# A change to a kernel

A Trainium2 kernel in Tile for eight cores. Each change is traced through the code before it is run; then its result is given, and at the end why.

## The inputs

From the reference program:

~~~python
kernel_name = 'mk_macaron_d1_jaxref_r4_72aa84'
~~~

The reference program's inputs, by name, type and shape, before any split over the cores:

~~~text
L0_attn_x: bfloat16 [8, 512, 512]
L0_attn_W_q: bfloat16 [512, 512]
L0_attn_W_k: bfloat16 [512, 128]
L0_attn_W_v: bfloat16 [512, 128]
L0_attn_W_o: bfloat16 [512, 512]
L0_ffn_w_gate: bfloat16 [512, 2048]
L0_ffn_w_up: bfloat16 [512, 2048]
L0_ffn_w_down: bfloat16 [2048, 512]
~~~

## The kernel

This version passes the check below.

~~~python
import numpy as np
import concourse.bass as bass
from concourse import mybir
BF = mybir.dt.bfloat16
F16 = mybir.dt.float16
F32 = mybir.dt.float32
I16 = mybir.dt.int16
U16 = mybir.dt.uint16
Alu = mybir.AluOpType
Act = mybir.ActivationFunctionType
AX = mybir.AxisListType.X
D, S, I = 512, 512, 2048
EPS = 1e-5
def input_shard_spec():
    return {"L0_attn_x": (("core_a", "core_b", "hbm"), None, None)}
def _tables():
    half = 16
    freqs = 1.0 / 10000.0 ** (np.arange(half, dtype=np.float32) / half)
    ang = np.arange(S, dtype=np.float32)[:, None] * freqs[None, :]
    cos, sin = np.cos(ang).astype(np.float32), np.sin(ang).astype(np.float32)
    c = np.zeros((32, S), np.float32)
    s = np.zeros((32, S), np.float32)
    c[0::2], c[1::2] = cos.T, cos.T
    s[0::2], s[1::2] = -sin.T, sin.T
    swap = np.zeros((128, 128), np.float32)
    for i in range(128):
        swap[i, i ^ 1] = 1.0
    r = np.float32(32.0 ** -0.25)
    return np.tile(c, (4, 1)) * r, np.tile(s, (4, 1)) * r, swap, np.eye(128, dtype=np.float32)
def kernel(tc, ins, outs):
    nc = tc.nc
    x_in = ins["L0_attn_x"]
    out = outs[0]
    V, A, G, PE = nc.vector, nc.scalar, nc.gpsimd, nc.tensor
    const = tc.sbuf_pool(name="const", bufs=1)
    work = tc.sbuf_pool(name="work", bufs=2)
    psum = tc.psum_pool(name="psum", bufs=1)
    with const as cp, work as wp, psum as pp:
        head = tc.manual_schedule()
        head.__enter__()
        xb = [cp.tile([128, D], BF, name=f"xb{t}") for t in range(4)]
        xr = x_in[0].rearrange("(t p) d -> t p d", p=128)
        ctab, stab, swapm, eye = _tables()
        ident = cp.tile([128, 128], F16, name="ident")
        swp = cp.tile([128, 128], F16, name="swp")
        cos_t = cp.tile([128, S], F16, name="cos_t")
        sin_t = cp.tile([128, S], F16, name="sin_t")
        wg = [cp.tile([128, 4, 512], BF, name=f"wg{b}") for b in range(4)]
        wu = [cp.tile([128, 4, 512], BF, name=f"wu{b}") for b in range(4)]
        wd = [cp.tile([128, 4, 512], BF, name=f"wd{b}") for b in range(4)]
        wq = cp.tile([128, 4, 512], BF, name="wq")
        wk = cp.tile([128, 4, 128], BF, name="wk")
        wv = cp.tile([128, 4, 128], BF, name="wv")
        wo = cp.tile([128, 4, 512], BF, name="wo")
        gr = ins["L0_ffn_w_gate"].rearrange("(k p) i -> p k i", p=128)
        ur = ins["L0_ffn_w_up"].rearrange("(k p) i -> p k i", p=128)
        dr = ins["L0_ffn_w_down"].rearrange("(b p j) h -> b p j h", p=128, j=4)
        def ld_g(e, b):
            e.dma_start(out=wg[b][:], in_=gr[:, :, b * 512:(b + 1) * 512])
        def ld_u(e, b):
            e.dma_start(out=wu[b][:], in_=ur[:, :, b * 512:(b + 1) * 512])
        def ld_d(e, b):
            e.dma_start(out=wd[b][:], in_=dr[b])
        def ld_w(e, dst, name):
            e.dma_start(out=dst[:], in_=ins[name].rearrange("(k p) i -> p k i", p=128))
        sy, sc = nc.sync, nc.scalar
        sy.dma_start(out=xb[0][:], in_=xr[0])
        sc.dma_start(out=xb[1][:], in_=xr[1])
        G.dma_start(out=ident[:], in_=nc.inline_tensor(eye, name="eye_c")[:, :])
        ld_g(sy, 0)
        ld_u(sc, 0)
        sy.dma_start(out=xb[2][:], in_=xr[2])
        sy.dma_start(out=xb[3][:], in_=xr[3])
        ld_g(sy, 1)
        ld_u(sy, 1)
        ld_d(sy, 0)
        ld_g(sy, 2)
        ld_u(sy, 2)
        ld_d(sy, 1)
        ld_g(sy, 3)
        ld_u(sy, 3)
        ld_d(sy, 2)
        ld_d(sy, 3)
        ld_w(sy, wk, "L0_attn_W_k")
        ld_w(sy, wq, "L0_attn_W_q")
        ld_w(sy, wv, "L0_attn_W_v")
        ld_w(sy, wo, "L0_attn_W_o")
        G.dma_start(out=swp[:], in_=nc.inline_tensor(swapm, name="swap_c")[:, :])
        G.dma_start(out=cos_t[:], in_=nc.inline_tensor(ctab, name="cos_c")[:, :])
        G.dma_start(out=sin_t[:], in_=nc.inline_tensor(stab, name="sin_c")[:, :])
        two_eye = cp.tile([128, 128], BF, name="two_eye")
        G.dma_start(out=two_eye[:], in_=nc.inline_tensor(2.0 * eye, name="eye2_c")[:, :])
        nhalf = cp.tile([128, 1], F32, name="nhalf")
        G.memset(nhalf[:], -0.5)
        warm = cp.tile([128, 1], F32, name="warm")
        A.activation(warm[:], nhalf[:], Act.Silu)
        vv = cp.tile([128, 4, 4, 33], F16, name="vv")
        turn = [0]
        def bank(tag="sa"):
            return pp.tile([128, 512], F32, name="sa", tag="sa", bufs=6)
        def bank2():
            turn[0] = (turn[0] + 1) % 3
            tag = "sb" if turn[0] == 0 else "sa"
            return [bank(tag), bank(tag)]
        def acc_tile(i, shape):
            return pp.tile(shape, F32, name=f"acc{i}", tag=f"acc{i}", bufs=1)
        def ln_stats(src):
            st = wp.tile([128, 6], F32, name="bnst", tag="bnst", bufs=3)
            V.bn_stats(st[:], src)
            return src, st
        def ln_rstd(sv):
            src, st = sv
            mv = wp.tile([128, 2], F32, name="bnmv", tag="bnmv", bufs=3)
            rs = wp.tile([128, 2], F32, name="bnrs", tag="bnrs", bufs=3)
            V.bn_aggr(mv[:], st[:])
            V.tensor_scalar(rs[:, 0:1], mv[:, 1:2], EPS, None, Alu.add)
            G.tensor_tensor(rs[:, 1:2], rs[:, 0:1], nhalf[:], Alu.pow)
            return src, mv, rs
        def ln_norm(sv):
            src, mv, rs = sv
            xn = wp.tile([128, D], F16, name="xn", tag="xn", bufs=3)
            V.tensor_scalar(xn[:], src, mv[:, 0:1], rs[:, 1:2], Alu.subtract, Alu.mult)
            return xn
        def ln_a(*srcs, eps=EPS):
            st = [ln_stats(x)[1] for x in srcs]
            mv = wp.tile([128, 2, 2], F32, name="bnmv2", tag="bnmv2", bufs=2)
            rs = wp.tile([128, 2, 2], F32, name="bnrs2", tag="bnrs2", bufs=2)
            for i in range(2):
                V.bn_aggr(mv[:, i, :], st[i][:])
            V.tensor_scalar(rs[:, 0, :], mv[:, :, 1], eps, None, Alu.add)
            G.tensor_tensor(rs[:, 1, :], rs[:, 0, :], nhalf[:].to_broadcast([128, 2]), Alu.pow)
            return [ln_norm((x, mv[:, i, :], rs[:, :, i])) for i, x in enumerate(srcs)]
        def t_tile(tag="sa"):
            return pp.tile([128, 4, 128], F16, name="tp", tag="sa" if tag == "sb" else tag, bufs=1 if tag == "acc0" else 6)
        def ln_b(xn, dstT, t, tag="sa"):
            tp = t_tile(tag)
            for k in range(4):
                PE.transpose(tp[:, k, :], xn[:, k * 128:(k + 1) * 128], ident[:])
            A.copy(dstT[:, :, t * 128:(t + 1) * 128], tp[:])
        class Ffn:
            def __init__(self, xT, c0, n, tanh=False):
                self.xT, self.c0, self.n, self.tanh = xT, c0, n, tanh
                self.s, self.hs = {}, {}
            def mm(self, ps, w, b, j0, js):
                n = self.n
                lw = w[b][:].rearrange("p k (c j) -> p k j c", j=4)
                for j in js:
                    for k in range(4):
                        PE.matmul(ps[:, j * n:(j + 1) * n], lhsT=lw[:, k, j0 + j, :],
                                  rhs=self.xT[:, k, self.c0:self.c0 + n], start=(k == 0), stop=(k == 3))
            def gu(self, b):
                n, J = self.n, 512 // self.n
                s16 = wp.tile([128, 4, n], F16, name="s16", tag="s16", bufs=3)
                u16 = wp.tile([128, 4, n], F16, name="u16", tag="u16", bufs=2)
                for j0 in range(0, 4, J):
                    gp, up = bank2()
                    self.mm(gp, wg, b, j0, range(J))
                    A.activation(s16[:, j0:j0 + J, :], gp[:].rearrange("p (j n) -> p j n", j=J), Act.Silu)
                    self.mm(up, wu, b, j0, range(J))
                    A.copy(u16[:, j0:j0 + J, :], up[:].rearrange("p (j n) -> p j n", j=J))
                self.s[b] = s16, u16
            def gu_steps(self, b):
                n = self.n
                s16 = wp.tile([128, 4, n], F16, name="s16", tag="s16", bufs=3)
                u16 = wp.tile([128, 4, n], F16, name="u16", tag="u16", bufs=2)
                self.s[b] = s16, u16
                gp = bank("sb")
                gv = gp[:].rearrange("p (j n) -> p j n", j=4)
                self.mm(gp, wg, b, 0, (0, 1))
                yield 1
                self.mm(gp, wg, b, 0, (2, 3))
                if self.tanh:
                    t16 = wp.tile([128, 4, n], F16, name="t16", tag="t16", bufs=1)
                    g16 = wp.tile([128, 4, n], F16, name="g16", tag="g16", bufs=1)
                    self.t16 = t16
                    A.activation(t16[:], gv, Act.Tanh, scale=0.5)
                    A.copy(g16[:], gv)
                    V.tensor_scalar(t16[:], t16[:], 1.0, None, Alu.add)
                    G.tensor_tensor(t16[:], t16[:], g16[:], Alu.mult)
                else:
                    A.activation(s16[:], gv, Act.Silu)
                yield 1
                up = bank("sb")
                self.mm(up, wu, b, 0, (0, 1))
                yield 1
                self.mm(up, wu, b, 0, (2, 3))
                A.copy(u16[:], up[:].rearrange("p (j n) -> p j n", j=4))
                if self.tanh:
                    G.tensor_tensor(s16[:], t16[:], u16[:], Alu.mult)
                yield 1
            def sp(self, b, hmul=None):
                for _ in self.sp_steps(b, hmul):
                    pass
            def sp_steps(self, b, hmul=None):
                n = self.n
                s16, u16 = self.s.pop(b)
                if self.tanh:
                    h = s16
                else:
                    h = wp.tile([128, 4, n], F16, name="h", tag="h", bufs=2)
                    V.tensor_tensor(h[:], s16[:], u16[:], Alu.mult)
                ab = wp.tile([128, 7, n], F16, name="ab", tag="ab", bufs=2)
                V.tensor_single_scalar(ab[:, 0:4, :].bitcast(U16), h[:].bitcast(U16), 0x7FFF, Alu.bitwise_and)
                V.tensor_scalar(ab[:, 4:7, :].bitcast(I16), ab[:, 0:3, :].bitcast(I16), 1, None, Alu.add)
                yield 1
                mx = wp.tile([128, 2, 2, n], F16, name="mx", tag="mx", bufs=1)
                V.tensor_tensor(mx[:, 0], ab[:, 2:5:2, :], ab[:, 3:6:2, :], Alu.max)
                V.tensor_tensor(mx[:, 1], ab[:, 2:5:2, :], ab[:, 3:6:2, :], Alu.min)
                yield 1
                th = wp.tile([128, 2, 2, n], F16, name="th", tag="th", bufs=1)
                a0 = ab[:, 1:5, :]
                pr = bass.AP(a0.tensor, a0.offset, [list(a0.ap[0]), [2 * n, 2], [3 * n, 2], [1, n]])
                def bc(i):
                    return mx[:, i].unsqueeze(2).to_broadcast([128, 2, 2, n])
                V.tensor_tensor(th[:], pr, bc(0), Alu.min)
                yield 1
                V.tensor_tensor(th[:], th[:], bc(1), Alu.max)
                mk = wp.tile([128, 4, n], F16, name="mk", tag="mk", bufs=2)
                V.tensor_tensor(mk[:], ab[:, 0:4, :], th[:].rearrange("p a b n -> p (a b) n"), Alu.is_ge)
                hs = wp.tile([128, 4, n], F16, name="hs", tag="hs", bufs=4)
                (hmul or G).tensor_tensor(hs[:], mk[:], h[:], Alu.mult)
                self.hs[b] = hs
                yield 1
            def dn(self, b, accs, res=None):
                hs = self.hs.pop(b)
                for tt, acc in enumerate(accs):
                    if b == 0 and res is not None:
                        PE.matmul(acc[:], lhsT=two_eye[:], rhs=res[tt][:], start=True, stop=False)
                    for j in range(4):
                        PE.matmul(acc[:], lhsT=hs[:, j, tt * 128:(tt + 1) * 128], rhs=wd[b][:, j, :],
                                  start=(b == 0 and j == 0 and res is None), stop=(b == 3 and j == 3))
        x1 = [cp.tile([128, D], F16, name=f"x1_{t}") for t in range(4)]
        x2 = [cp.tile([128, D], F32, name=f"x2_{t}") for t in range(4)]
        xT1 = cp.tile([128, 4, S], F16, name="xT1")
        xT2 = cp.tile([128, 4, S], F16, name="xT2")
        xT3 = xT1
        qT = [cp.tile([128, S], F16, name=f"qT{m}") for m in range(4)]
        kz = [cp.tile([128, S], F16, name=f"kz{g}") for g in range(4)]
        def rope_proj(dst, lw, c0):
            n = 256
            ps = bank()
            for k in range(4):
                PE.matmul(ps[:, 0:n], lhsT=lw(k), rhs=xT2[:, k, c0:c0 + n], start=(k == 0), stop=(k == 3))
            q16 = wp.tile([128, n], F16, name="q16", tag="q16", bufs=4)
            A.copy(q16[:], ps[:, 0:n])
            return q16, dst, c0
        def rope_fin(st):
            q16, dst, c0 = st
            n = 256
            ps = bank("sb")
            PE.matmul(ps[:, 0:n], lhsT=swp[:], rhs=q16[:], start=True, stop=True)
            t1 = wp.tile([128, n], F16, name="t1", tag="t1", bufs=2)
            t2 = wp.tile([128, n], F16, name="t2", tag="t2", bufs=2)
            G.tensor_tensor(t1[:], q16[:], cos_t[:, c0:c0 + n], Alu.mult)
            if dst is None and c0 > 0:
                V.tensor_tensor(t2[:], ps[:, 0:n], sin_t[:, c0:c0 + n], Alu.mult)
                for g in range(4):
                    r = slice(32 * g, 32 * g + 32)
                    V.tensor_tensor(kz[g][r, c0:c0 + n], t1[r, :], t2[r, :], Alu.add)
                return
            A.copy(t2[:], ps[:, 0:n])
            G.tensor_tensor(t2[:], t2[:], sin_t[:, c0:c0 + n], Alu.mult)
            if dst is None:
                G.tensor_tensor(t2[:], t2[:], t1[:], Alu.add)
                for g in range(4):
                    r = slice(32 * g, 32 * g + 32)
                    A.copy(kz[g][r, c0:c0 + n], t2[r, :])
            else:
                G.tensor_tensor(dst[:, c0:c0 + n], t1[:], t2[:], Alu.add)
        def k_proj(half):
            return rope_proj(None, lambda k: wk[:, k, :], half * 256)
        def q_proj(half, m):
            return rope_proj(qT[m], lambda k: wq[:, k, m * 128:(m + 1) * 128], half * 256)
        def v_proj(t):
            ps = bank()
            for k in range(4):
                PE.matmul(ps[:, 0:128], lhsT=xT2[:, k, t * 128:(t + 1) * 128], rhs=wv[:, k, :], start=(k == 0), stop=(k == 3))
            A.copy(vv[:, t, :, 0:32], ps[:, 0:128].rearrange("p (g d) -> p g d", g=4))
        def two():
            return [acc_tile(i, [128, 512]) for i in range(2)]
        def emit1(t0, acc):
            for i in range(2):
                V.scalar_tensor_tensor(x1[t0 + i][:], acc[i][:], 0.5, xb[t0 + i][:], Alu.mult, Alu.add)
            return ln_a(x1[t0][:], x1[t0 + 1][:])
        fa, fb = Ffn(xT1, 0, 256), Ffn(xT1, 256, 256)
        xn = ln_a(xb[0][:], xb[1][:])
        for t in range(2):
            ln_b(xn[t], xT1, t)
        fa.gu(0)
        xn = ln_a(xb[2][:], xb[3][:])
        for g in range(4):
            G.memset(kz[g][:], 0.0)
        G.memset(vv[:], 1.0)
        head.__exit__(None, None, None)
        fa.sp(0)
        for t in range(2):
            ln_b(xn[t], xT1, 2 + t)
        fa.gu(1)
        fa.sp(1)
        fa.gu(2)
        acc = two()
        fa.dn(0, acc)
        fa.sp(2)
        fa.gu(3)
        fa.dn(1, acc)
        fa.sp(3)
        fb.gu(0)
        fa.dn(2, acc)
        fb.sp(0)
        fb.gu(1)
        fa.dn(3, acc)
        xn = emit1(0, acc)
        fb.sp(1)
        fb.gu(2)
        acc = two()
        fb.dn(0, acc, xb[2:4])
        fb.sp(2)
        fb.gu(3)
        A.activation(warm[:], fb.s[3][0][:, 3, 255:256], Act.Exp)
        fb.dn(1, acc)
        for t in range(2):
            ln_b(xn[t], xT2, t)
        fb.sp(3, V)
        kp = k_proj(0)
        qp = [q_proj(0, m) for m in range(2)]
        fb.dn(2, acc)
        rope_fin(kp)
        v_proj(0)
        v_proj(1)
        with tc.manual_schedule(engines={mybir.EngineType.DVE, mybir.EngineType.Pool, mybir.EngineType.PE}):
            fb.dn(3, acc)
            xn = ln_a(acc[0][:], acc[1][:], eps=4.0 * EPS)
            for i in range(2):
                A.activation(x1[2 + i][:], acc[i][:], Act.Copy, scale=0.5)
            rope_fin(qp[0])
            rope_fin(qp[1])
            for t in range(2):
                ln_b(xn[t], xT2, 2 + t)
            kp = k_proj(1)
            v_proj(2)
            rope_fin(kp)
            v_proj(3)
        pend, av, o16 = {}, {}, {}
        cur = {}
        GROUP = 99
        def score(t, m, g):
            if g == 0:
                cur["p"] = wp.tile([128, 4, 512], F16, name="p16", tag="p16", bufs=3)
                cur["n"] = wp.tile([128, 4], F32, name="nm", tag="nm", bufs=4)
            p16, nm = cur["p"], cur["n"]
            tok = slice(t * 128, (t + 1) * 128)
            if 4 * t + m < GROUP:
                ps = bank()
                PE.matmul(ps[:], lhsT=qT[m][:, tok], rhs=kz[g][:], start=True, stop=True)
            else:
                if g == 0:
                    cur["s"] = [bank() for _ in range(4)]
                    for i in range(4):
                        r = slice(32 * i, 32 * i + 32)
                        PE.matmul(cur["s"][i][:], lhsT=qT[m][r, tok], rhs=kz[i][r, :], start=True, stop=True)
                ps = cur["s"][g]
            V.tensor_reduce(nm[:, g:g + 1], ps[:], AX, Alu.max, negate=True)
            A.activation(p16[:, g, :], ps[:], Act.Exp, bias=nm[:, g:g + 1])
            if g == 3:
                pT = wp.tile([128, 16, 128], F16, name="pT", tag="pT", bufs=3)
                nc.sync.dma_start_transpose(pT[:], p16[:].rearrange("p g k -> p (g k)"))
                pend[t, m] = pT
        def av_steps(t, m):
            if m == 0:
                o16[t] = wp.tile([128, 16, 32], F16, name="o16", tag="o16", bufs=2)
            if m % 2 == 0:
                av[0] = acc_tile(1, [128, 8, 33])
            a = av[0]
            pT = pend.pop((t, m))
            for g in range(4):
                for kt in range(4):
                    PE.matmul(a[:, 4 * (m % 2) + g, :], lhsT=pT[:, 4 * g + kt, :], rhs=vv[:, kt, g, :],
                              start=(kt == 0), stop=(kt == 3))
                if g < 3 and (t, m) != (0, 3):
                    yield 1
            if m % 2 == 1:
                rc = wp.tile([128, 8], F32, name="rc", tag="rc", bufs=2)
                V.reciprocal(rc[:], a[:, :, 32])
                V.tensor_tensor(o16[t][:, 4 * m - 4:4 * m + 4, :], a[:, :, 0:32],
                                rc[:].unsqueeze(2).to_broadcast([128, 8, 32]), Alu.mult)
            yield 1
        def fin_steps(t):
            tag = ("sb", "acc0", "sa", "sa")[t]
            tp = t_tile(tag)
            of = o16.pop(t)[:].rearrange("p h d -> p (h d)")
            for k in range(4):
                PE.transpose(tp[:, k, :], of[:, k * 128:(k + 1) * 128], ident[:])
            oT = wp.tile([128, 4, 128], F16, name="oT", tag="oT", bufs=2)
            A.copy(oT[:], tp[:])
            yield 1
            if t:
                yield 1
            ps = acc_tile(0, [128, 512]) if tag == "acc0" else bank(tag)
            PE.matmul(ps[:], lhsT=ident[:], rhs=x1[t][:], start=True, stop=False)
            for k in range(4):
                PE.matmul(ps[:], lhsT=oT[:, k, :], rhs=wo[:, k, :], start=False, stop=(k == 3))
            yield 1
            A.copy(x2[t][:], ps[:])
            sv = x2[t][:], ln_stats(ps[:])[1]
            yield 1
            sv = ln_rstd(sv)
            yield 1
            xn = ln_norm(sv)
            yield 1
            ln_b(xn, xT3, t, "sa" if t else "sb")
        def q_steps(half, m):
            qp = q_proj(half, m)
            yield 1
            rope_fin(qp)
        yb = xb
        every = [cp.tile([128, 8, D], BF, name=f"every{t}") for t in range(4)]
        f2 = [Ffn(xT3, t * 128, 128, tanh=(t < 2)) for t in range(4)]
        acc2 = {}
        def emit2(t):
            V.scalar_tensor_tensor(yb[t][:], acc2[t][:], 0.25 if f2[t].tanh else 0.5, x2[t][:], Alu.mult, Alu.add)
        def fdn(t, b):
            if b == 0:
                acc2[t] = acc_tile(1 if t == 3 else 0, [128, 512])
            f2[t].dn(b, [acc2[t]])
            if b == 3:
                emit2(t)
        LAG = 2
        FIRST = 30
        live, spq, dnq, at = [], [], [], {}
        def start(sub, g):
            at.setdefault(sub, []).append(g)
        def dn_steps(i):
            t, b = divmod(i, 4)
            if b == 0:
                acc2[t] = acc_tile(1 if t == 2 else 0, [128, 512])
            hs = f2[t].hs.pop(b)
            for j in range(4):
                PE.matmul(acc2[t][:], lhsT=hs[:, j, :], rhs=wd[b][:, j, :],
                          start=(b == 0 and j == 0), stop=(b == 3 and j == 3))
                if j < 3:
                    yield 1
            if b == 3:
                yield 1
                emit2(t)
                done.append(t)
        done = []
        for s in range(16):
            start(20 if s == 3 else 4 * (s + LAG) + (0 if s % 2 else 1), av_steps(s // 4, s % 4))
        urgent = []
        for t in range(4):
            urgent.append(fin_steps(t))
            start(16 * t + (23 if t else 21), urgent[t])
        for m in (2, 3):
            start(3 * m - 6, q_steps(0, m))
        for m in range(4):
            start(8 + 6 * m, q_steps(1, m))
        for u in range(16):
            start(FIRST + 4 * u, f2[u // 4].gu_steps(u % 4))
        sp_at = {FIRST + 4 * u + (8 if u < 8 else 4): u for u in range(7)}
        for u in range(7, 16):
            sp_at[FIRST + 4 * u + (7 if u == 7 else 5)] = u
        def run_sub(i):
            if i < 64:
                score(i // 16, i // 4 % 4, i % 4)
            live.extend(at.pop(i, []))
            if i in sp_at:
                u = sp_at.pop(i)
                spq.append((u, f2[u // 4].sp_steps(u % 4, V if u >= 8 else None)))
            for g in list(live):
                if g in urgent:
                    with tc.high_priority(offset=80):
                        more = next(g, 0)
                else:
                    more = next(g, 0)
                if not more:
                    live.remove(g)
            for _ in range(len(spq)):
                u, g = spq[0]
                if not next(g, 0):
                    spq.pop(0)
                    dnq.append((i + 2 if u < 8 else i + 1, dn_steps(u)))
                    if not spq:
                        break
            if dnq and dnq[0][0] <= i and not next(dnq[0][1], 0):
                dnq.pop(0)
        OPEN = 80
        pool_order = tc.manual_schedule(engines={mybir.EngineType.Pool})
        for i in range(OPEN):
            if i == 50:
                pool_order.__enter__()
            run_sub(i)
            if i == FIRST + 32:
                A.activation(warm[:], f2[1].t16[:, 3, 127:128], Act.Silu)
        orr = out.rearrange("r (t p) d -> t p r d", p=128)
        with tc.collective(replica_groups=[list(range(8))], shared_outs=[e[:] for e in every], sems=4) as cc:
            incs = {}
            def send(t):
                incs[t] = cc.remote_dma_broadcast_einops(every[t][:], yb[t][:], remote_sem=cc.sems[t], repeat="R p f -> S p R f")
            def recv(t):
                cc.wait_inc(cc.sems[t], incs[t], acquire=[every[t][:]])
                nc.sync.dma_start(out=orr[t], in_=every[t][:])
            i, got = OPEN, {}
            while at or live or spq or dnq or sp_at:
                run_sub(i)
                for t in done:
                    if t not in incs:
                        send(t)
                        got[t] = i + 5
                for t in list(got):
                    if got[t] <= i and t < 3:
                        recv(t)
                        got.pop(t)
                i += 1
            for t in range(4):
                if t not in incs:
                    send(t)
            for t in sorted(set(got) | {3}):
                recv(t)
        pool_order.__exit__(None, None, None)
~~~

## The check

Each version is built for the chip and then run in the instruction-level simulator with its race detector on. The run must end, and the outputs must be finite and agree with the reference within bounds. A version can fail by a data race, a semaphore race, a deadlock, NaN or inf, wrong values, a read of memory that it has not written, or a refusal by the build. The simulator fills memory that was never written with NaN and refuses most reads of bytes that still belong to an earlier tile. Tile gives a tile its slot at its first write; tiles of one tag take their slots in the order in which the code first writes them, while other ready work may be reordered; a deadlock over slots is found when the kernel is built.

## Change 1, to the kernel above

~~~diff
--- before.py
+++ after.py
@@ -425,7 +425,7 @@
             if b == 3:
                 emit2(t)
         LAG = 2
-        FIRST = 30
+        FIRST = 32
         live, spq, dnq, at = [], [], [], {}
         def start(sub, g):
             at.setdefault(sub, []).append(g)
@@ -445,11 +445,11 @@
                 done.append(t)
         done = []
         for s in range(16):
-            start(20 if s == 3 else 4 * (s + LAG) + (0 if s % 2 else 1), av_steps(s // 4, s % 4))
+            start(20 if s == 3 else 4 * (s + LAG) + (1 if s % 2 else 2), av_steps(s // 4, s % 4))
         urgent = []
         for t in range(4):
             urgent.append(fin_steps(t))
-            start(16 * t + (23 if t else 21), urgent[t])
+            start(16 * t + (25 if t else 21), urgent[t])
         for m in (2, 3):
             start(3 * m - 6, q_steps(0, m))
         for m in range(4):
@@ -483,7 +483,7 @@
                         break
             if dnq and dnq[0][0] <= i and not next(dnq[0][1], 0):
                 dnq.pop(0)
-        OPEN = 80
+        OPEN = 82
         pool_order = tc.manual_schedule(engines={mybir.EngineType.Pool})
         for i in range(OPEN):
             if i == 50:
~~~

### Trace

1. Hunks, in order.
 - `FIRST` 30→32: moves the `gu_steps` starts, `sp_at` and the warm Silu at `FIRST + 32`. `gu_steps` touches tags s16, u16, t16, g16 and "sa", and reads xT3.
 - `av_steps` starts: the offset goes from 0 to 1 for odd s and from 1 to 2 for even s. Step s=3 stays at 20. It touches bank acc1, pT, rc and o16.
 - `fin_steps` starts: 23→25 for t>0, and t=0 stays at 21. It touches o16, tp, x2, xT3.
 - `OPEN` 80→82: the point where the collective opens.

2. `FIRST`. Does each `gu_steps` come after its `ln_b` into xT3?
 - For t=0, `fin_steps` starts at 21 and has no extra yield. Its ps is at 22, x2 at 23, rstd at 24, norm at 25, `ln_b` at 26. The first gu is at 32.
 - For t=1 the start is 41: transposes 41, extra yield 42, ps 43, x2 44, rstd 45, norm 46, `ln_b` 47. The gu for u=4 is at 48.
 - For t=3 the start is 73 and `ln_b` is at 79. The gu for u=12 is at 80.
 Each margin is at least one sub-step, so the reads follow the writes.

3. Warm Silu: `f2[1].t16` is read at i=64. The step u=7 starts at 60, and `self.t16 = t16` with its Tanh write comes on the second `next`, at 61. The name and bytes exist by 64, which is below OPEN=82.

4. `av_steps` starts by hand, from `4 * (s + LAG) + (1 if s % 2 else 2)`:
 - s=0 starts at 8+2=10 and runs g=0..3 at 10, 11, 12, 13.
 - s=1 starts at 12+1=13 and runs 13 to 16.
 - s=2 starts at 16+2=18.
 - s=3 starts at the fixed 20.
 - s=4 starts at 26 (26 to 29), s=5 at 29 (29 to 32). s=15 starts at 69 and ends at 72.
 At 13, s=0 is earlier in `live` than s=1, so its g=3 is issued first. For s=4 and s=5 the same holds at 29.

5. Does s=2 finish before s=3 evaluates the shared bank? Both use `av[0]`: m=2 allocates it through `if m % 2 == 0`, and m=3 takes the same tile.
 - s=2 is (t,m)=(0,2). The line `if g < 3 and (t, m) != (0, 3): yield 1` yields after each of g=0, 1, 2. So g=0 is at 18, g=1 at 19, g=2 at 20, g=3 at 21.
 - s=3 is (0,3), for which that line never yields. All four of its g run in one `next` at sub 20, and then, since m%2 is 1, `V.reciprocal(rc[:], a[:, :, 32])` and the `V.tensor_tensor` over `a[:, :, 0:32]`.
 In sub 20, `for g in list(live)` advances s=2 first (g=2 into `a[:, 2, :]`), then s=3 (slots 4 to 7), then the reads of all eight slots. Slot 3 is written only at sub 21.

6. With the earlier offset, s=2 began at 17 and its g=3 fell at 20, ahead of s=3 in `live`. The fixed 20 was therefore the earliest legal trip. The diff moved s=2 by one and left that constant, which removes the order.

7. Can scheduling restore it? Tile derives dependences from the order in which code issues accesses. The reciprocal precedes the matmul into `a[:, 3, :]`, so that matmul becomes a later write that waits for the read. No reordering makes the read see the result. This holds on every schedule.

8. What do the bytes of slot 3 hold? Tag acc1 has bufs=1. The bank's slot 3 (columns 99 to 131) was last written for the (0,0)/(0,1) tile, already released. The new tile has written slots 0 to 2 and 4 to 7 only. The read thus covers bytes that still belong to an earlier tile, which the simulator refuses. Were it let through, heads 4·3−4+3=11 of o16 for t=0 would carry stale values.

9. `fin_steps` for t=0 pops o16[0] at 21, after s=3 wrote it at 20, so the key exists. For t=1, s=7 starts at 37 and its final step is at 40, before 41. For t=3, s=15 ends at 72, before 73. These close.

10. `OPEN`=82: `run_sub` is continued from i=82 without a gap. The `send` calls test `t not in incs` after `done` is filled, so an early completion is still sent. The Pool manual order still begins at 50; no new inversion is printed there.

11. Weighing: the single certain fault is the reciprocal at sub 20 reading slot 3 of a fresh acc1 tile before its only writer at sub 21. It is met early in attention, before any output. Forecast: a read of memory that the tile has not written and that holds an earlier tile's data.

Verdict before the run: it reads memory that it has not written, or goes out of bounds (chance of passing: 3 in 100).

### Result

The version read memory that it had not written, or went out of bounds.

~~~text
concourse.bass_interp.WorkerFailure: Worker process crashed during simulation: 1 (exit code 1), 2 (exit code 1), 3 (exit code 1), 4 (exit code 1), 5 (exit code 1), 6 (exit code 1), 7 (exit code 1), 8 (exit code 1)
Worker 1 raised RuntimeError: Attempt to read data for psum tensor acc1_1109 (id: 85) accessed memory that's potentially conflicting with
- acc1_1018 (line 106, id: 74)
(The other workers' errors are in this exception's `raised`, and on stderr.)
~~~

## Trying a fix

Step 5 found this fault. The message fits it: the tile being read, acc1_1109, is likely the (0,2)/(0,3) bank, and acc1_1018 (line 106) an earlier holder of those bytes. The repair must issue s=3 after the fourth head of s=2 but before `fin_steps(0)`; starting it at 21 does both.

~~~diff
--- before.py
+++ after.py
@@ -446,5 +446,5 @@
         done = []
         for s in range(16):
-            start(20 if s == 3 else 4 * (s + LAG) + (1 if s % 2 else 2), av_steps(s // 4, s % 4))
+            start(21 if s == 3 else 4 * (s + LAG) + (1 if s % 2 else 2), av_steps(s // 4, s % 4))
         urgent = []
         for t in range(4):
~~~

At 21, `live` holds s=2, then s=3, then `fin_steps(0)`, because the attention starts are registered first. All eight slots are therefore written before the reciprocal, and `o16[0]` exists before it is popped. The down projection takes acc1 only at 75, after s=15 ends at 72, and acc0 at 46, after its last use at 44. The remaining risk is a slot deadlock or race around the moved Pool order or collective; none is visible. Chance of passing: 88 in 100.

The patched version passed the check.

The run confirms that starting s=3 at 21 cures the fault without undoing the change; it gives up only the old start at 20 and one sub-step between s=3 and `fin_steps(0)`. It was not run on a chip. The forecast's "takes acc1 only at 75" is false: that work may start from 75, but `dnq` serves one generator at a time, so it begins at 80. The forecast's "moved Pool order" is also inexact: that order still begins at 50, and only the work around it moved. No other place needs mending.

## Why change 1 failed

A read must be issued after the writes that give it every byte it takes. Tile keeps the issue order of a read and a write of the same bytes of a tile, so it cannot move the read behind a write issued later. The rule comes from the stated check: most reads of bytes that still belong to an earlier tile are refused. Before the change, the order inside `live` protected the read, with no sub-step to spare. On a chip the early read takes old PSUM contents, and head 11 of the first token block comes out wrong.

The trace in hindsight. Step 5 decided it. Recounted, the starts 18, 20, 26, 29 and 69 hold, as do the `ln_b` subs 26, 47 and 79 and head 11. Step 8's claim that slot 3 was last written for the (0,0) and (0,1) tile fits the printed order; the message names `acc1_1018` without saying which pair that is. The first run in the simulator stopped before it tested the later parts of the shifted schedule. The patched version keeps `FIRST` at 32, the `fin_steps` starts at 25 and `OPEN` at 82, and passes with them together; none was tested alone.

To carry over. When start offsets of cooperating generators are shifted, recount every hard-coded start among them, and check that every write to a shared tile is still issued before the read that needs its bytes.
